# A change to a kernel

A Trainium2 kernel in raw Bass. Each change is traced through the code before it is run; then its result is given, and at the end why.

## The inputs

The reference program's inputs, by name, type and shape:

~~~text
x: float32 [4, 1024, 256]
ctx_1024: float32 [4, 64, 256]
itok_BxS_8_8191: int32 [4, 1024]
itok_BxS2_1_8191: int32 [4, 64]
mask_BxSxS2_if1: int32 [4, 1024, 64]
mask_Bx1xSxS2_bf0: bool [4, 1, 1024, 64]
L0_attn_Wq: float32 [256, 64]
L0_attn_Wk: float32 [256, 64]
L0_attn_Wv: float32 [256, 64]
L0_attn_Wo: float32 [64, 256]
L0_attn_bo: float32 [256]
L0_attn_Wg: float32 [256, 1]
L0_attn_bg: float32 [1]
L0_attn_decay_param: float32 [1]
L0_xattn_W_q: float32 [256, 256]
L0_xattn_W_k: float32 [256, 256]
L0_xattn_W_v: float32 [256, 256]
L0_xattn_W_o: float32 [256, 256]
L0_ffn_w12: float32 [8, 512, 256]
L0_ffn_w3: float32 [8, 256, 256]
L0_ffn_shared_w1: float32 [1024, 256]
L0_ffn_shared_w2: float32 [1024, 256]
L0_ffn_shared_w3: float32 [256, 1024]
L0_ffn_router_w: float32 [8, 256]
L0_ffn_expert_bias: float32 [8]
L1_attn_global_token: float32 [1, 1, 256]
L1_attn_qkv_w: float32 [768, 256]
L1_attn_proj_w: float32 [256, 256]
L1_attn_proj_b: float32 [256]
L1_xattn_Wq: float32 [256, 256]
L1_xattn_bq: float32 [256]
L1_xattn_Wk: float32 [256, 256]
L1_xattn_bk: float32 [256]
L1_xattn_Wv: float32 [256, 256]
L1_xattn_bv: float32 [256]
L1_xattn_Wo: float32 [256, 256]
L1_xattn_bo: float32 [256]
L1_ffn_w1: float32 [1024, 256]
L1_ffn_b1: float32 [1024]
L1_ffn_w2: float32 [256, 1024]
L1_ffn_b2: float32 [256]
~~~

## The kernel

This version passes the check below. Parts that the changes do not touch are left out, as marked.

~~~python
from contextlib import ExitStack
import concourse.bass as bass
from concourse import mybir
P = 128
F32 = mybir.dt.float32
F32R = mybir.dt.float32r
BF16 = mybir.dt.bfloat16
F16 = mybir.dt.float16
FP8 = mybir.dt.float8e4
I32 = mybir.dt.int32
ALU = mybir.AluOpType
ACT = mybir.ActivationFunctionType
AX = mybir.AxisListType
B, S, D = 4, 1024, 256
# ... lines 15 to 21 left out
NH, HD = 16, 16
# ... lines 23 to 31 left out
KT = CH + 1
class Pools:
    def __init__(self, nc, ctx, prefix):
# ... lines 35 to 37 left out
        self.settled = self.sem("settled")
    def start(self):
        for sem in self.from_one:
            self.nc.sync.sem_inc(sem, 1)
# ... lines 42 to 51 left out
    def sem(self, name, from_one=True):
        self.sems.append(self.nc.alloc_semaphore(f"{self.prefix}_{name}"))
        if from_one:
            self.from_one.append(self.sems[-1])
        return self.sems[-1]
    def pair(self, name, from_one=True):
        return [self.sem(f"{name}{p}", from_one) for p in range(2)]
# ... lines 59 to 70 left out
class Norm:
    def __init__(self, pl, tiles=SUB):
        self.tiles, self.pl = tiles, pl
# ... lines 74 to 78 left out
        self.stats_done = pl.sem("ln_stats_done")
        self.moments_done = pl.sem("ln_moments_done")
        self.half_set = pl.sem("ln_half_set")
        self.veps_done = pl.sem("ln_veps_done")
        self.rstd_done = pl.sem("ln_rstd_done")
# ... lines 84 to 107 left out
def linear_attention(nc, xT, x, x_out, w_qk, w_kvg, w_o, b_g, decay_param, ident):
    with ExitStack() as ctx:
        pl = Pools(nc, ctx, "la")
# ... lines 111 to 114 left out
        idn = pl.sb("ident", [P, P])
# ... lines 116 to 131 left out
        at = pl.sb("at", [P, B, P])
# ... lines 133 to 146 left out
        consts = pl.sem("consts")
        sig_done, dec_done, ones_set, dfull_done, table_done, state_set = (
            pl.sem(n) for n in ("sig_done", "dec_done", "ones_set", "dfull_done", "table_done", "state_set"))
        loaded, stored = pl.pair("loaded"), pl.pair("stored")
        x_used, projected, q_copied, qd_copied, k_copied = (
            pl.sem(n) for n in ("x_used", "projected", "q_copied", "qd_copied", "k_copied"))
        gate_done, gate2_done, gv_done, kd_done = (pl.sem(n) for n in ("gate_done", "gate2_done", "gv_done", "kd_done"))
        a_ready, a_masked, o_ready, s_ready, s_updated, o_copied = (
            pl.sem(n) for n in ("a_ready", "a_masked", "o_ready", "s_ready", "s_updated", "o_copied"))
        y_ready, added, out_done = (pl.sem(n) for n in ("y_ready", "added", "out_done"))
# ... lines 157 to 162 left out
        def _(sp):
# ... lines 164 to 168 left out
            sp.dma_start(idn[:], ident).then_inc(consts, 16)
# ... lines 170 to 200 left out
        def _(dve):
# ... lines 202 to 214 left out
            dve.tensor_tensor_scan(tri[:], dfull[:], idn[:], 0.0, ALU.mult, ALU.add).then_inc(table_done, 1)
# ... lines 216 to 296 left out
def cross_attention(nc, name, x, x_out, ctxT, w_q, w_k, w_v, w_o, mask, consts_in, b_q=None, b_k=None, b_v=None,
# ... lines 298 to 300 left out
    with ExitStack() as ctx:
        pl = Pools(nc, ctx, name)
        idn = pl.sb("ident", [P, P])
# ... lines 304 to 344 left out
        consts, pos_init, x_again = pl.sem("consts"), pl.pair("pos_init"), pl.pair("x_again")
# ... lines 346 to 350 left out
        (k_ready, v_ready, k_laid, v_laid, v_now, kpos_done, bias_done, bias_added, x_turned, x_copied, q_ready,
         q_copied, s_ready, masked, topped, shifted, exped, summed, plus_one, den_done, divided, e_turned, e_copied,
         o_ready, o_copied, y_ready, added, out_done, pen_half, pen_done, pos_done, vb_done, xb_done) = (
            pl.sem(n) for n in names)
# ... lines 355 to 362 left out
        def _(sp):
# ... lines 364 to 369 left out
            for dst, src in ((wk, w_k), (wv, w_v), (idn, ident_in), (kmask, kmask_in), (vmask, vmask_in), (wq, w_q), (wo, w_o)):
# ... lines 371 to 587 left out
        def _(pe):
            def turn_rows(g, j, p):
                pe.wait_ge(loaded[p], 1 + j * n_loads + n_loads)
                for k in range(KC):
                    for t in range(SUB):
                        last = pe.transpose(ps_g[:, k, t * P:(t + 1) * P], xr[:, p, t, k * P:(k + 1) * P], idn[:])
# ... lines 594 to 615 left out
            def turn_e(g, s, before=2):
                pe.wait_ge(divided, 1 + g * SUB + (s + 1))
                for r in range(2):
                    if before or s:
                        pe.wait_ge(e_copied, 1 + g * 8 + (2 * s + r - 1))
                    for u in range(4):
                        last = pe.transpose(ps_t[:, r, u * P:(u + 1) * P], e[:, s, 8 * r + 2 * u:8 * r + 2 * u + 2], idn[:])
# ... lines 623 to 685 left out
def routed_feed_forward(nc, x, x_out, w_up, w_down, w_router, b_expert, before, ident):
    with ExitStack() as ctx:
        pl = Pools(nc, ctx, "ff")
        idn = pl.sb("ident", [P, P])
# ... lines 690 to 716 left out
        consts, loaded, stored = pl.sem("consts"), pl.pair("loaded"), pl.pair("stored")
# ... lines 718 to 720 left out
        (x_used, x_turned, x_copied, r_ready, scored, bias_done, ahead_done, tied_done, tied_low, ahead_all, place_done,
         chosen_done, gates_done, h_ready, silu_done, h_done, high_done, low_done, h_used, y_added, out_done, x_split,
         w_high, w_split) = (pl.sem(n) for n in names)
# ... lines 724 to 737 left out
        def _(sp):
            for dst, src in ((idn, ident), (wr, w_router), (lower, before)):
# ... lines 740 to 897 left out
        def _(pe):
            pe.wait_ge(consts, 1 + n_consts)
            def turn_rows(g, j, p):
# ... lines 901 to 903 left out
                for k in range(KC):
                    for t in range(SUB):
                        last = pe.transpose(ps_h[0][:, k, t * P:(t + 1) * P], xr[:, p, t, k * P:(k + 1) * P], idn[:])
# ... lines 907 to 951 left out
def quantized_feed_forward(nc, x, x_out, w_up, b_up, w_down, b_down, ident):
    with ExitStack() as ctx:
        pl = Pools(nc, ctx, "fq")
        NU = H1 // P
        idn = pl.sb("ident", [P, P])
# ... lines 957 to 974 left out
        consts, loaded, stored = pl.sem("consts"), pl.pair("loaded"), pl.pair("stored")
        names = ("x_used", "w2_done", "b2_done", "w1_high", "w1_split", "x_turned", "x_copied",
                 "x_split", "h_ready", "h_done", "y_ready", "z_done", "added", "out_done")
        (x_used, w2_done, b2_done, w1_high, w1_split, x_turned, x_copied, x_split, h_ready, h_done, y_ready, z_done, added,
         out_done) = (pl.sem(n) for n in names)
# ... lines 980 to 986 left out
        def _(sp):
            for dst, src in ((idn, ident), (w1, w_up), (w2, w_down), (b1, b_up)):
# ... lines 989 to 1058 left out
        def _(pe):
            pe.wait_ge(consts, 1 + n_consts)
            pe.wait_ge(w2_done, 2)
            def turn_rows(g, j, p):
                pe.wait_ge(loaded[p], 1 + j * 16 + 16)
                for k in range(KC):
                    for t in range(SUB):
                        last = pe.transpose(ps_x[:, k, t * P:(t + 1) * P], xr[:, p, t, k * P:(k + 1) * P], idn[:])
# ... lines 1067 to 1089 left out
def self_attention_inputs(nc, x, global_token, w_q, w_k, w_v, q_parts, k_parts, v, ident):
    with ExitStack() as ctx:
        pl = Pools(nc, ctx, "si")
        idn = pl.sb("ident", [P, P])
# ... lines 1094 to 1108 left out
        consts, loaded, stored, g_stored = pl.sem("consts"), pl.pair("loaded"), pl.pair("stored"), pl.sem("g_stored", from_one=False)
        names = ("x_turned", "x_copied", "qk_ready", "high_done", "rest_done", "middle_done", "low_done", "v_ready", "v_copied",
                 "kg_ready", "vg_ready", "g_high", "g_rest", "g_middle", "g_low", "vg_copied")
        (x_turned, x_copied, qk_ready, high_done, rest_done, middle_done, low_done, v_ready, v_copied,
         kg_ready, vg_ready, g_high, g_rest, g_middle, g_low, vg_copied) = (pl.sem(n) for n in names)
# ... lines 1114 to 1123 left out
        def _(sp):
            for dst, src in ((idn, ident), (wq, w_q), (wk, w_k), (wv, w_v), (gt, global_token)):
# ... lines 1126 to 1205 left out
        def _(pe):
            pe.wait_ge(consts, 1 + n_consts)
            for c in range(KC):
                for k in range(KC):
                    last = pe.matmul(ps_x[:, 0, c:c + 1], wk[:, k, c * P:(c + 1) * P], gt[:, k:k + 1], start=k == 0, stop=k == KC - 1)
            last.then_inc(kg_ready, 1)
            for k in range(KC):
                last = pe.matmul(ps_v[0:1, 0], gt[:, k:k + 1], wv[:, k], start=k == 0, stop=k == KC - 1)
            last.then_inc(vg_ready, 1)
            pe.wait_ge(g_rest, 2)
            pe.wait_ge(vg_copied, 2)
            def turn_rows(g, j, p):
                pe.wait_ge(loaded[p], 1 + j * 16 + 16)
                pe.wait_ge(x_copied, 1 + g * KC)
                for k in range(KC):
                    for t in range(SUB):
                        last = pe.transpose(ps_x[:, k, t * P:(t + 1) * P], xr[:, p, t, k * P:(k + 1) * P], idn[:])
                    last.then_inc(x_turned, 1)
            turn_rows(0, 0, 0)
            def turn(g, j, p, before, end):
                pe.wait_ge(x_copied, 1 + g * KC + KC)
                for c in range(NC):
                    w = (wq, wk)[c // KC]
                    pe.wait_ge(rest_done, 1 + g * NC)
                    for k in range(KC):
                        last = pe.matmul(ps_qk[:, c], w[:, k, (c % KC) * P:(c % KC + 1) * P], xT[:, p, k], start=k == 0, stop=k == KC - 1)
                    last.then_inc(qk_ready, 1)
                if not end:
                    turn_rows(g + 1, j + p, 1 - p)
                for h in range(2):
                    pe.wait_ge(v_copied, 1 + g * 2)
                    for t in (2 * h, 2 * h + 1):
                        for k in range(KC):
                            last = pe.matmul(ps_v[:, t], xT[:, p, k, t * P:(t + 1) * P], wv[:, k], start=k == 0, stop=k == KC - 1)
                    last.then_inc(v_ready, 1)
            peeled_pairs(pe, NG, turn)
def self_attention(nc, q_parts, k_parts, v, oT, sums, penalty_q, penalty_k, late_half, late_pen, ident):
    with ExitStack() as ctx:
        pl = Pools(nc, ctx, "sa")
        R = 4
        NT = B * NH // R
        q_rows, k_rows = (0, 0, 1, 1, 0, 2), (0, 1, 0, 1, 2, 0)
        KR = len(q_rows) * HD
        idn = pl.sb("ident", [P, P])
        penq = pl.sb("penq", [P, P], BF16)
        penk = pl.sb("penk", [P, P], BF16)
        lateh = pl.sb("lateh", [P, P], BF16)
        latep = pl.sb("latep", [P, 64], BF16)
        cf = pl.sb("cf", [P, 4, P])
        qs = pl.sb("qs", [KR + 1, R, R, S], BF16)
        ks = pl.sb("ks", [KR + 1, R, R, N1 + 3], BF16)
        vin = pl.sb("vin", [P, R, KT, R, HD])
        v4 = pl.sb("v4", [P, R, KT, R, 32])
        mx = pl.sb("mx", [P, R, CH, 3])
        neg = pl.sb("neg", [P, R * CH])
        negT = pl.sb("negT", [R * CH, 2, P], BF16)
        pT = pl.sb("pT", [P, 2, R, 512])
        o4 = pl.sb("o4", [P, 2, 2, 512])
        NB_M, NB_X = 3, 3
        ps_m = pl.psum("ps_m", [P, NB_M, 512])
        ps_x = pl.psum("ps_x", [P, NB_X, 512])
        ps_o = pl.psum("ps_o", [P, 2, 512])
        SPREAD, NEG_AFTER = 0.9, 1
        m_units = [(g, i, n, lo, min(lo + 512, (P * i + 192) if i < CH - 1 else N1))
                   for i in range(CH) for n, lo in enumerate(range(0, (P * i + 192) if i < CH - 1 else N1, 512)) for g in range(R)]
        NM = len(m_units)
        steps = []
        for h in (1, 0):
            for c in range(KT):
                lo, hi = max(0, c * P - 1, h * 512), (h + 1) * 512
                if lo < hi:
                    steps.append((h, c, lo, hi))
        NX = len(steps)
        first_of = {h: min(k for k, u in enumerate(steps) if u[0] == h) for h in range(2)}
        last_of = {h: max(k for k, u in enumerate(steps) if u[0] == h) for h in range(2)}
        pieces = []
        for k, (h, c, lo, hi) in enumerate(steps):
            w = steps[k - 1][3] - steps[k - 1][2] if k else 0
            cut = w // 2 if w > 128 and k - 1 not in first_of.values() else 0
            pieces += [("scores", k, 0, hi - lo), ("scores", k, 1, hi - lo)] + ([("values", k - 1, (0, cut), 4 * cut)] if cut else [])
            pieces += [("scores", k, 2, hi - lo), ("scores", k, 3, hi - lo)] + ([("values", k - 1, (cut, w), 4 * (w - cut))] if w else [])
        work = [piece[3] + 120 for piece in pieces]
        m_until = [min(NM, round(NM * sum(work[:i + 1]) / (sum(work) * SPREAD))) for i in range(len(work))]
        turn_neg_at = min(i for i, m in enumerate(m_until) if m == NM) + NEG_AFTER
        consts, consts_done, zeroed = pl.sem("consts"), pl.sem("consts_done"), pl.sem("zeroed")
        loaded = [pl.sem(f"loaded{i}") for i in range(R)]
        neg_back, stored = pl.pair("neg_back"), pl.pair("stored")
        names = ("v_done", "m_ready", "m_done", "neg_done", "neg_turned", "x_ready", "exped", "pv_done", "o_copied")
        v_done, m_ready, m_done, neg_done, neg_turned, x_ready, exped, pv_done, o_copied = (pl.sem(n) for n in names)
        n_loads = 16 * (2 * len(q_rows) + 2)
        n_stores = 16 * 2 * R
        pl.start()
        block = ctx.enter_context(nc.Block())
        q_v = q_parts.rearrange("z (s g e) (b t) -> z s b e g t", g=R, e=HD, b=B)
        k_v = k_parts.rearrange("z b (s g e) n -> z b s e g n", g=R, e=HD)
        v_v = v[:, 0:S].rearrange("b (c p) (s f) -> b s p c f", p=P, f=R * HD)
        v_l = v[:, S:N1].rearrange("b o (s f) -> b s o f", f=R * HD)
        oT_v = oT.rearrange("(s g e) (b t) -> s b g e t", g=R, e=HD, b=B)
        sums_v = sums.rearrange("(s g) (b t) -> s b g t", g=R, b=B)
        def turns(eng, body):
            with eng.Fori(0, B - 1) as b:
                for s in range(R):
# ... lines 1308 to 1317 stand in the diff
            sp.wait_ge(m_done, 1 + n_copied * (NM + 1))
# ... lines 1319 to 1330 stand in the diff
                    neg_back_in(sp, n + 2, (s + 1) % R, b)
                sp.wait_ge(o_copied, 1 + n * 2 + 2)
                for g in range(R):
                    sp.dma_start(oT_v[s, b, g], o4[32 * g:32 * g + HD, s % 2].rearrange("p h t -> p (h t)")).then_inc(stored[s % 2], 16)
                    sp.dma_start(sums_v[s, b, g:g + 1], o4[32 * g + HD:32 * g + HD + 1, s % 2].rearrange("p h t -> p (h t)")).then_inc(stored[s % 2], 16)
                if not tail:
                    sp.wait_ge(pv_done, 1 + n * NX + NX)
                    loads(sp, b + 1, s)
            turns(sp, turn)
            for p in range(2):
# ... lines 1341 to 1351 stand in the diff
                pl.settle(pool)
                pool.tensor_copy(v4[:, s, :, :, 0:HD], vin[:, s]).then_inc(v_done, 1)
            turns(pool, turn)
        @block.scalar
        def _(act):
            def copy_out(n, b, s, h):
                act.wait_ge(pv_done, 1 + n * NX + (last_of[h] + 1))
                act.wait_ge(stored[s % 2], 1 + (b * 2 + s // 2) * n_stores + n_stores)
                act.activation(o4[:, s % 2, h], ps_o[:, h], ACT.Copy).then_inc(o_copied, 1)
            def turn(n, b, s, tail):
                for k, (h, c, lo, hi) in enumerate(steps):
                    act.wait_ge(pv_done, 1 + n * NX + max(0, k - 1))
                    rows, w = (P, hi - lo) if c < CH else (1, 1)
                    for g in range(R):
                        act.wait_ge(x_ready, 1 + n * (R * NX) + (R * k + g + 1))
                        act.activation(pT[0:rows, k % 2, g, 0:w], ps_x[0:rows, (R * k + g) % NB_X, 0:w], ACT.Exp,
                                       scale=0.25).then_inc(exped, 1)
                    if k == last_of[1] + 1:
                        copy_out(n, b, s, 1)
                copy_out(n, b, s, 0)
            for p in range(2):
                act.sem_inc(stored[p], n_stores)
            turns(act, turn)
        @block.vector
        def _(dve):
            dve.wait_ge(consts, 1 + 16 * 5)
            for i, dst in enumerate((penq, penk, lateh, latep)):
                last = dve.tensor_copy(dst[:], cf[:, i, 0:dst.shape[1]])
            last.then_inc(consts_done, 1)
            dve.memset(mx[:], 3.0 * NEG).then_inc(consts_done, 1)
            dve.wait_ge(consts_done, 3)
            def maxima(n, s, reused):
                for i, (g, t, blk, lo, hi) in enumerate(m_units):
                    dve.wait_ge(m_ready, 1 + n * NM + (i + 1))
                    dve.tensor_reduce(mx[:, g, t, blk:blk + 1], ps_m[:, i % NB_M, 0:hi - lo], axis=AX.X, op=ALU.max).then_inc(m_done, 1)
                dve.wait_ge(m_done, 1 + n * (NM + 1) + NM)
                dve.wait_ge(neg_turned, 1 + n)
                dve.tensor_reduce(neg[:], mx[:].rearrange("p g t k -> p (g t) k"), axis=AX.X, op=ALU.max, negate=True).then_inc(neg_done, 1)
                dve.wait_ge(neg_turned, 1 + n + 1)
                dve.wait_ge(neg_back[s % 2], 1 + reused * 16)
                dve.tensor_copy(negT[:, s % 2], ps_m[0:R * CH, 0, 0:P]).then_inc(m_done, 1)
            maxima(0, 0, 0)
            def turn(n, b, s, tail):
                if not (tail and s == R - 1):
                    maxima(n + 1, (s + 1) % R, b * 2 + (s + 1) // 2)
            turns(dve, turn)
        @block.tensor
        def _(pe):
            def maximum(n, s, i):
                g, t, blk, lo, hi = m_units[i]
                pe.wait_ge(m_done, 1 + n * (NM + 1) + max(0, i + 1 - NB_M))
                a, z = max(lo, P * t + 64), min(hi, P * t + 192)
                last = pe.matmul(ps_m[:, i % NB_M, 0:hi - lo], qs[0:KR, s, g, t * P:(t + 1) * P], ks[0:KR, s, g, lo:hi],
                                 start=True, stop=True)
                if a < z:
                    last = pe.matmul(ps_m[:, i % NB_M, a - lo:z - lo], penq[0:2, :], penk[0:2, a - P * t - 64:z - P * t - 64],
                                     start=False, stop=True, skip_group_check=True)
                last.then_inc(m_ready, 1)
            def turn_neg(n):
                pe.wait_ge(neg_done, 1 + n + 1)
                pe.transpose(ps_m[0:R * CH, 0, 0:P], neg[:], idn[:]).then_inc(neg_turned, 1)
            def scores(n, s, k, g):
                h, c, lo, hi = steps[k]
                i = R * k + g
                to = ps_x[:, i % NB_X]
                pe.wait_ge(exped, 1 + n * (R * NX) + max(0, i + 1 - NB_X))
                if c == CH:
                    last = pe.matmul(to[0:1, 0:1], ks[:, s, g, S:N1], qs[:, s, g, S - 1:S], start=True, stop=True)
                else:
                    a, z = max(lo, P * c - 1), min(hi, P * c + 63)
                    last = pe.matmul(to[:, 0:hi - lo], ks[:, s, g, c * P:(c + 1) * P], qs[:, s, g, lo:hi], start=True, stop=True)
                    if a < z:
                        last = pe.matmul(to[:, a - lo:z - lo], lateh[0:1, :], latep[0:1, 0:z - a],
                                         start=False, stop=True, skip_group_check=True)
                last.then_inc(x_ready, 1)
            def values(n, s, k, part):
                h, c, lo, hi = steps[k]
                rows, w = (P, hi - lo) if c < CH else (1, 1)
                a, z = part
                if a == 0:
                    pe.wait_ge(exped, 1 + n * (R * NX) + R * (k + 1))
                    if k == 0:
                        pe.wait_ge(o_copied, 1 + n * 2)
                    pl.settle(pe)
                for g in range(R):
                    last = pe.matmul(ps_o[32 * g:32 * g + 32, h, 512 - w + a:512 - w + z], v4[0:rows, s, c, g],
                                     pT[0:rows, k % 2, g, a:z], start=k == first_of[h], stop=k == last_of[h],
                                     skip_group_check=True)
                if z == w:
                    last.then_inc(pv_done, 1)
            pe.wait_ge(consts_done, 3)
            pe.wait_ge(loaded[0], 1 + n_loads)
# ... lines 1444 to 1449 stand in the diff
                pe.wait_ge(v_done, 1 + n + 1)
                if ahead:
                    nxt = (s + 1) % R
                    pe.wait_ge(loaded[nxt], 1 + (b + (s + 1) // R) * n_loads + n_loads)
                done = 0
                for i, (what, k, part, _) in enumerate(pieces):
                    if what == "scores":
                        scores(n, s, k, part)
                    else:
                        values(n, s, k, part)
                    if ahead:
                        for m in range(done, m_until[i]):
                            maximum(n + 1, nxt, m)
                        done = m_until[i]
                        if i == turn_neg_at:
                            turn_neg(n + 1)
                values(n, s, NX - 1, (0, 1))
            turns(pe, turn)
def self_attention_output(nc, x, x_out, oT, sums, w_o, b_o, spread, ident):
    with ExitStack() as ctx:
        pl = Pools(nc, ctx, "so")
        idn = pl.sb("ident", [P, P])
        wo = pl.sb("wo", [P, KC, D])
        bo = pl.sb("bo", [P, D])
        spr = pl.sb("spr", [NH, KC, P])
        xr = pl.sb("xr", [P, 2, SUB, D])
        ot = pl.sb("ot", [P, 2, KC, G])
        sm = pl.sb("sm", [NH, 2, G])
        rs = pl.sb("rs", [P, SUB, NH])
        rsT = pl.sb("rsT", [NH, G])
        on = pl.sb("on", [P, 2, KC, G])
        xb = pl.sb("xb", [P, 2, SUB, D])
        rows = pl.sb("rows", [P, SUB, D])
        yout = pl.sb("yout", [P, 2, SUB, D])
        norm = Norm(pl)
        ps_s = pl.psum("ps_s", [P, 512])[:, 0:SUB * NH].rearrange("p (t h) -> p t h", h=NH)
        ps_r = pl.psum("ps_r", [P, G])
        ps_b = pl.psum("ps_b", [P, KC, G])
        ps_y = pl.psum("ps_y", [P, SUB, D])
        consts, loaded, stored = pl.sem("consts"), pl.pair("loaded"), pl.pair("stored")
        names = ("s_turned", "inverted", "r_turned", "r_copied", "spread_done", "divided", "y_ready",
                 "xb_done", "added", "out_done")
        (s_turned, inverted, r_turned, r_copied, spread_done, divided, y_ready, xb_done, added,
         out_done) = (pl.sem(n) for n in names)
        n_consts = 16 * 4
        pl.start()
        block = ctx.enter_context(nc.Block())
        x_v = x.rearrange("(t p) d -> p t d", p=P)
        out_v = x_out.rearrange("(t p) d -> p t d", p=P)
        oT_v = oT.rearrange("(c p) n -> p c n", p=P)
        @block.sync
        def _(sp):
            for dst, src in ((idn, ident), (wo, w_o), (spr, spread)):
                sp.dma_start(dst[:], src).then_inc(consts, 16)
            sp.dma_start(bo[:], b_o.to_broadcast([P, D])).then_inc(consts, 16)
            def load(g, p):
                sp.dma_start(sm[:, p], sums[:, bass.ds(g * G, G)]).then_inc(loaded[p], 16)
                sp.dma_start(ot[:, p], oT_v[:, :, bass.ds(g * G, G)]).then_inc(loaded[p], 16)
                sp.dma_start(xr[:, p], x_v[:, bass.ds(g * SUB, SUB)]).then_inc(loaded[p], 16)
            for p in range(2):
                load(p, p)
            def turn(g, j, p, before, end):
                if type(g) is not int or g + 2 < NG:
                    sp.wait_ge(divided, 1 + g * KC + KC)
                    pl.settle(sp)
                    sp.wait_ge(xb_done, 1 + g + 1)
                    pl.settle(sp)
                    load(g + 2, p)
                sp.wait_ge(out_done, 1 + g + 1)
                pl.settle(sp)
                sp.dma_start(out_v[:, bass.ds(g * SUB, SUB)], yout[:, p]).then_inc(stored[p], 16)
            peeled_pairs(sp, NG, turn)
            for p in range(2):
                sp.wait_ge(stored[p], 1 + 16 * (NG // 2))
        @block.gpsimd
        def _(pool):
            norm.gpsimd_start(pool)
            pool.wait_ge(consts, 1 + n_consts)
            def with_bias(g, j, p):
                pool.wait_ge(loaded[p], 1 + j * 48 + 48)
# ... lines 1530 to 1582 left out
        def _(pe):
            pe.wait_ge(consts, 1 + n_consts)
            def turn_sums(g, j, p):
                pe.wait_ge(loaded[p], 1 + j * 48 + 48)
                pl.settle(pe)
                for t in range(SUB):
                    last = pe.transpose(ps_s[:, t], sm[:, p, t * P:(t + 1) * P], idn[0:NH, 0:NH])
                last.then_inc(s_turned, 1)
            def turn_inverses(g):
                pe.wait_ge(inverted, 1 + g + 1)
                for t in range(SUB):
                    last = pe.transpose(ps_r[0:NH, t * P:(t + 1) * P], rs[:, t], idn[:])
# ... lines 1595 to 1622 left out
def program(nc, a, out):
# ... lines 1624 to 1631 left out
    linear_attention(nc, a["xT"], a["x"], x1, a["la_wqk"], a["la_wkvg"], a["la_wo"], a["la_bg"], a["la_decay"], a["ident"])
    cross_attention(nc, "xa", x1, x2, a["ctxT"], a["xa_wq"], a["xa_wk"], a["xa_wv"], a["xa_wo"], a["xa_mask"],
                    (a["ident"], a["kmask"], a["vmask"]), q_pos=a["q_pos"], k_pos=a["k_pos"], slopes=a["slopes"],
                    pos_rows=a["pos_rows"])
    routed_feed_forward(nc, x2, x3, a["ff_up"], a["ff_down"], a["ff_router"], a["ff_bias"], a["before"], a["ident"])
    self_attention_inputs(nc, x3, a["sa_global"], a["sa_wq"], a["sa_wk"], a["sa_wv"], q_parts, k_parts, v, a["ident"])
    self_attention(nc, q_parts, k_parts, v, oT, sums, a["penalty_q"], a["penalty_k"], a["late_half"], a["late_pen"], a["ident"])
    self_attention_output(nc, x3, x4, oT, sums, a["sa_wo"], a["sa_bo"], a["spread"], a["ident"])
    cross_attention(nc, "xb", x4, x5, a["ctxT"], a["xb_wq"], a["xb_wk"], a["xb_wv"], a["xb_wo"], a["xb_mask"],
                    (a["ident"], a["kmask"], a["vmask"]), b_q=a["xb_bq"], b_k=a["xb_bk"], b_v=a["xb_bv"], b_o=a["xb_bo"])
    quantized_feed_forward(nc, x5, out, a["fq_up"], a["fq_b1"], a["fq_down"], a["fq_b2"], a["ident"])
def arrays_of(i):
# ... lines 1644 to 1653 left out
    a = {"x": x, "xT": np.ascontiguousarray(x.T), "ident": np.eye(P, dtype=f)}
# ... lines 1655 to 1662 left out
    a["kmask"] = np.where(part[:, None] // HD == np.arange(8), f(0.25), f(0.0))
    a["vmask"] = np.where(part[:, None] // 64 == np.arange(32) // HD, f(1.0), f(0.0))
# ... lines 1665 to 1685 left out
    before = np.arange(NE)[None, :] < np.arange(NE)[:, None]
# ... lines 1687 to 1700 left out
    head = np.arange(NH)[:, None, None] == (np.arange(D) // HD).reshape(KC, P)[None]
# ... lines 1702 to 1716 left out
~~~

## The check

Each version is built for the chip and then run in the instruction-level simulator with its race detector on. The run must end, and the outputs must be finite and agree with the reference within bounds. A version can fail by a data race, a semaphore race, a deadlock, NaN or inf, wrong values, a read of memory that it has not written, or a refusal by the build. The simulator fills memory that was never written with NaN and refuses most reads of bytes that still belong to an earlier tile.

## Change 1, to the kernel above

~~~diff
--- before.py
+++ after.py
@@ -1308,10 +1308,12 @@
                     body(b * R + s, b, s, False)
             for s in range(R):
                 body((B - 1) * R + s, B - 1, s, True)
-        def loads(sp, b, s):
+        def loads(sp, b, s, start=False):
             for j, (zq, zk) in enumerate(zip(q_rows, k_rows)):
                 sp.dma_start(qs[HD * j:HD * (j + 1), s], q_v[zq, s, b]).then_inc(loaded[s], 16)
                 sp.dma_start(ks[HD * j:HD * (j + 1), s, :, 0:N1], k_v[zk, b, s]).then_inc(loaded[s], 16)
+            if start:
+                sp.wait_ge(zeroed, 1 + 1)
             sp.dma_start(vin[:, s, 0:CH].rearrange("p c r e -> p c (r e)"), v_v[b, s]).then_inc(loaded[s], 16)
             sp.dma_start(vin[0:1, s, CH].rearrange("p r e -> p (r e)"), v_l[b, s]).then_inc(loaded[s], 16)
         def neg_back_in(sp, n_copied, s, k):
@@ -1319,12 +1321,12 @@
             sp.dma_start(qs[KR:KR + 1, s].rearrange("o g (i t) -> o (g i) t", t=P), negT[:, s % 2]).then_inc(neg_back[s % 2], 16)
         @block.sync
         def _(sp):
-            sp.dma_start(idn[:], ident).then_inc(consts, 16)
             for i, src in enumerate((penalty_q, penalty_k, late_half, late_pen)):
                 sp.dma_start(cf[:, i, 0:src.shape[1]], src).then_inc(consts, 16)
-            sp.wait_ge(zeroed, 5)
             for s in range(R):
-                loads(sp, 0, s)
+                loads(sp, 0, s, start=True)
+                if s == 0:
+                    sp.dma_start(idn[:], ident).then_inc(consts, 16)
             neg_back_in(sp, 1, 0, 0)
             def turn(n, b, s, tail):
                 if not (tail and s == R - 1):
@@ -1341,11 +1343,11 @@
                 sp.wait_ge(stored[p], 1 + n_stores * (NT // 2) + n_stores)
         @block.gpsimd
         def _(pool):
-            pool.memset(ks[:], 1.0).then_inc(zeroed, 1)
             pool.memset(vin[:], 0.0).then_inc(zeroed, 1)
             pool.memset(v4[:], 0.0).then_inc(zeroed, 1)
-            pool.wait_ge(zeroed, 4)
+            pool.wait_ge(zeroed, 3)
             pool.memset(v4[:, :, :, :, HD:HD + 1], 1.0).then_inc(zeroed, 1)
+            pool.memset(ks[KR:KR + 1], 1.0).then_inc(zeroed, 1)
             pool.wait_ge(zeroed, 5)
             def turn(n, b, s, tail):
                 pool.wait_ge(loaded[s], 1 + b * n_loads + n_loads)
@@ -1444,6 +1446,7 @@
             for i in range(NM):
                 maximum(0, 0, i)
             turn_neg(0)
+            pe.wait_ge(zeroed, 5)
             def turn(n, b, s, tail):
                 ahead = not (tail and s == R - 1)
                 pe.wait_ge(neg_back[s % 2], 1 + (b * 2 + s // 2) * 16 + 16)
~~~

### Trace

**Step 1. The hunks.**
- Hunk 1: `loads` gains `start`; with it, `sp.wait_ge(zeroed, 1 + 1)` stands between the `qs`/`ks` DMAs and the `vin` DMAs.
- Hunk 2: `sp.wait_ge(zeroed, 5)` is removed; the four first `loads` get `start=True`; the `idn` DMA (semaphore `consts`) moves behind `loads(sp, 0, 0)`.
- Hunk 3: `pool.memset(ks[:], 1.0)` is removed; the inner wait falls from 4 to 3; `pool.memset(ks[KR:KR + 1], 1.0)` is added last.
- Hunk 4: `pe.wait_ge(zeroed, 5)` is added after `turn_neg(0)`.

**Step 2. Values of `zeroed`.** `pl.start()` raises it to 1. The GpSimd increments in program order are: `vin` memset, `v4` memset, then `pool.wait_ge(zeroed, 3)`, then the `v4` ones column and the `ks` ones row. That is four increments, total 5, as before.
- `pool.wait_ge(zeroed, 3)`: only two increments are issued before it, so 3 means both memsets are complete. The ones column overwrites zeroed bytes in order.
- The waits for 5 on GpSimd and TensorE need all four increments.

**Step 3. `sp.wait_ge(zeroed, 2)`: can the wrong increment meet it?** The value 2 is the first increment. The `vin` memset and the `v4` memset are issued with no wait between them. The later two sit behind the wait for 3, so they cannot come first. Could the `v4` memset finish first? The Trainium skill, GPSIMD Engine Reference, says an instruction completes when all eight cores are done with it. It warns that a core starts the next instruction as soon as its own share is finished, with no barrier between cores. Both memsets cover all 128 partitions, so each core works through its 16 partitions of `vin` and then its 16 of `v4`. The `v4` memset completes only when the slowest core has finished its `v4` share, which follows that core's `vin` share. The warning concerns reading another core's partitions, and neither memset reads. All increments come from this one engine, so 2 stands for the `vin` memset. For s = 1, 2, 3 the wait is already met.

**Step 4. `vin` writers.** The memset writes all of `vin`. The two DMAs write `vin[:, s, 0:CH]` and `vin[0:1, s, CH]` after the wait of step 3. Partitions 1 to 127 of chunk `CH` keep the memset's zero. The reader `pool.tensor_copy(v4[:, s, :, :, 0:HD], vin[:, s])` follows `pool.wait_ge(zeroed, 5)` and `loaded[s]`. Both writers therefore precede it.

**Step 5. `ks`: who writes what is read?** `q_rows` has 6 entries, so KR = 96 and `ks` has 97 partitions. The DMAs write rows 16j to 16j+15 for j = 0 to 5, that is rows 0 to 95, columns `0:N1`. The new memset writes row 96, all columns. Never written now: rows 0 to 95, columns N1 to N1+2.
- `maximum` reads `ks[0:KR, s, g, lo:hi]`. `S = 1024`, the `v_v` view gives CH = 8, and `v_l` takes the single row `S:N1`, so N1 = 1025. For i = 0, hi = 192. For i = 3 the limit is 576, with blocks 0:512 and 512:576. For i = 6 the limit is 960. For i = 7 the blocks are 0:512, 512:1024 and 1024:1025. No hi passes N1.
- `scores` reads `ks[:, s, g, c * P:(c + 1) * P]` for c up to 7, ending at 1024, and `ks[:, s, g, S:N1]` for c = 8.

The three pad columns are outside every printed read. The DMAs and the memset now run unordered, but on partitions 0 to 95 against partition 96, so no byte is shared. The memset is a bf16 SBUF write starting at partition 96, a quadrant start, one partition wide, and GpSimd may write SBUF. Row 96 is read only by `scores`, inside `turn`, behind the new `pe.wait_ge(zeroed, 5)`. `maximum(0, 0, i)` runs before that wait and stops at row 95.

**Step 6. Early DMAs into `qs` and `ks`.** Those for s = 0 now start with no wait on `zeroed`. The `cf` DMAs already started that way, straight after `pl.start()`, but into other bytes. The memsets touch `vin`, `v4` and `ks` row 96 only, so nothing printed in this function collides. What orders this stage after the previous one lies in the left-out lines of `Pools`.

**Step 7. The `idn` load: who waits for it?** Its one reader here is `pe.transpose(ps_m[0:R * CH, 0, 0:P], neg[:], idn[:])` in `turn_neg`. TensorE never waits on `consts` directly; it waits `consts_done >= 3`. VectorE does `dve.wait_ge(consts, 1 + 16 * 5)` = 81 before its copies. Five DMAs still increment `consts`: four `cf` and one `idn`. The Trainium skill, DMA: Bandwidth & Descriptors, warns that a partial count on a shared semaphore proves nothing; 81 is the full count, so all five have landed. Then `last.then_inc(consts_done, 1)` and the `mx` memset give 3. The chain is `idn` DMA, `consts` 81, `consts_done` 3, then `turn_neg(0)`, and it survives the move.

**Step 8. A cycle?** The sync engine issues 4 `cf` DMAs and 12 DMAs for s = 0, then waits `zeroed >= 2`. That needs only the first GpSimd instruction, which waits on nothing printed. It then issues two `vin` DMAs, `idn`, and s = 1 to 3. `loaded[s]` still gets 14 × 16 = 224 = `n_loads`, so `pe.wait_ge(loaded[0], 225)` is met. `neg_back_in(sp, 1, 0, 0)` waits `m_done >= 1 + (NM + 1)`, after `idn` was issued. GpSimd reaches 5 on its own memsets, which releases TensorE's new wait. Every wait has a producer upstream of it.

**Step 9. What went with `sp.wait_ge(zeroed, 5)`.** It covered `ks` (step 5), `vin` (step 3) and, through `loaded`, `v4`. `values` reads `v4` after `pe.wait_ge(v_done, 1 + n + 1)`, raised by a copy behind `pool.wait_ge(zeroed, 5)`, and now also after TensorE's own wait. Later trips: `loads(sp, b + 1, s)` has `start=False` and follows `pv_done >= 1 + n * NX + NX`; for n = 0, 7 and 11 the expressions are unchanged. By then TensorE has passed `zeroed >= 5`. Row 96 of `ks` is never reloaded and stays 1.0 through n = 15, as before.

**Step 10. Neighbours of the new memset.** It follows the `v4` ones memset with no wait; the tensors differ and neither reads. Nobody waits for the value 4, so their completion order does not matter.

**Step 11. Weighing.** No read reaches unwritten bytes, values are unchanged, and no cycle forms. The riskiest new access is the pair of `vin` DMAs released at `zeroed >= 2` while the `v4` memset may still be in flight. `sp.wait_ge(zeroed, 1 + 1)` closes it, given the per-core order of step 3; a stricter reading by the race detector would report a race there. Next in risk is the read of `ks` row 96, closed by `pe.wait_ge(zeroed, 5)`. A refusal of the one-partition memset is the smaller risk. The forecast is a pass.

Verdict before the run: it passes the check (chance of passing: 82 in 100).

### Result

The version failed with a data race.

~~~text
RaceCondition: Serialization hazard (Pool instruction with Q7 core 6 writing SBUF partitions 96-111 then Pool instruction with Q7 core 0 writing SBUF partitions 96-111): the earlier instruction is Pool instruction #191 and engine Pool is only synchronized with Pool instructions through #190 when the current instruction issues; two Q7 cores both reading, or both writing, the same 16 SBUF partitions at the same time can corrupt data and hang the Pool engine (seen on trn2 hardware). Make the Pool engine wait for the earlier instruction's completion before it issues the current one.
Earlier instruction:
I-11197 :  PL Memset wait:S[sa_zeroed]>=3 out=[dt.float32@sa_v4_set+16:[[4608, 128], [32, 144]]] mode=Const constant=1065353216  update:S[sa_zeroed]++1
Current instruction:
I-11198 :  PL Memset out=[dt.bfloat16@sa_ks_set+1579008:[[16448, 1], [1, 16448]]] mode=Const constant=16256  update:S[sa_zeroed]++1
~~~

## Trying a fix

The message names two Pool memsets. The earlier, #191 with `wait:S[sa_zeroed]>=3`, writes the ones column of `v4` on 128 partitions; Q7 core 6 writes 96-111. The current one writes one bf16 partition of `ks`, row KR = 96. Cores are counted from the operand's start partition, so its core 0 writes that row. `pool.wait_ge(zeroed, 3)` counts only the start value and the `vin` and `v4` memsets, so Pool is synchronized through #190. The added line `pool.memset(ks[KR:KR + 1], 1.0)` then issues without waiting for #191. Step 10 saw only distinct tensors; separate bytes do not remove this hazard. The repair must wait between the two: `zeroed` reaches 4 exactly when #191 completes. The other printed Pool operands here start at partition 0.

~~~diff
--- before.py
+++ after.py
@@ -1348,4 +1348,5 @@
             pool.wait_ge(zeroed, 3)
             pool.memset(v4[:, :, :, :, HD:HD + 1], 1.0).then_inc(zeroed, 1)
+            pool.wait_ge(zeroed, 4)
             pool.memset(ks[KR:KR + 1], 1.0).then_inc(zeroed, 1)
             pool.wait_ge(zeroed, 5)
~~~

At 4 all three earlier memsets are complete, so core 0 cannot meet core 6 on partitions 96-111. The `ks` memset still brings the total to 5, and `pool.wait_ge(zeroed, 5)` separates it from the `v4` copy. The new wait needs only earlier Pool work, so no cycle forms. The remaining risk is the early release of sync at 2 while the `v4` increment is outstanding, or a left-out stage boundary; both weigh less than the cure. Chance of passing: 86 in 100.

The patched version passed the check.

The run confirms the repair in the simulator's check; the patched version was not run on a chip. It cures the fault, because the ones memset is complete before the row memset issues. It gives up the overlap of those two memsets and keeps every part of the change. "The repair must wait between the two" is too strong: another engine could write row 96 instead.

## Why change 1 failed

The rule comes from the message: two Q7 cores may not both read, or both write, the same 16 partitions at the same time, even where no byte is shared. Before the change, the unwaited memsets of `ks`, `vin` and `v4` all started at partition 0, which kept each partition group on one core, and `pool.wait_ge(zeroed, 4)` finished them before the ones column. The message reports corruption and hangs on trn2 hardware.

The trace in hindsight. Step 10 visited the exact pair and closed it: "the tensors differ and neither reads." Its conclusion, "their completion order does not matter", is false. It never asked which core executes the new memset. Step 5 had the deciding fact, "starting at partition 96, a quadrant start, one partition wide", but tested only legality and byte overlap. Step 3's remark that the warning "concerns reading another core's partitions" reports the skill page correctly, but the hazard is wider than that warning: two writers count as well. Step 11 therefore ranked the wrong access as riskiest: the `vin` DMAs behind `sp.wait_ge(zeroed, 1 + 1)` stand unchanged in the patched version, and the simulator accepted them. The counts 81, 224, 225 and 5 recount correctly.

To carry over. When a change leaves two GpSimd compute instructions whose operands start at different partitions with no completion wait between them, count the cores from each operand's start. Check whether two different cores both read, or both write, the same 16 partitions, even when the tensors differ.
